# A change to a kernel

A Trainium2 kernel in raw Bass. Each change is traced through the code before it is run; then its result is given, and at the end why.

## The inputs

From the reference program:

~~~python
kernel_name = 'mk_flamingo_gated_d1_seqx_r4_f62d6f'
~~~

The reference program's inputs, by name, type and shape:

~~~text
x: float32 [16, 100, 512]
ctx_2048: float32 [16, 361, 512]
mask_BxS2_bf1: bool [16, 361]
g_xattn: float32 [1]
g_ffn: float32 [1]
L0_xattn_Wq: float32 [512, 512]
L0_xattn_Wk: float32 [512, 128]
L0_xattn_Wv: float32 [512, 128]
L0_xattn_Wo: float32 [512, 512]
L0_ffn_w_gate: float32 [2048, 512]
L0_ffn_w_up: float32 [2048, 512]
L0_ffn_w_down: float32 [512, 2048]
L0_ffn_ln_weight: float32 [2048]
~~~

## The kernel

This version passes the check below. Parts that the changes do not touch are left out, as marked.

~~~python
from contextlib import ExitStack
import concourse.bass as bass
from concourse import mybir
F32 = mybir.dt.float32
F32R = mybir.dt.float32r
BF16 = mybir.dt.bfloat16
U8 = mybir.dt.uint8
U16 = mybir.dt.uint16
ALU = mybir.AluOpType
ACT = mybir.ActivationFunctionType
AX_X = mybir.AxisListType.X
P = 128
B, SQ, D = 16, 100, 512
SK = 361
SKP = SK + 1
CT_BUFS = 3
G, HPG, DH = 4, 4, 32
H = G * HPG
HQ = HPG * SQ
C = D // P
CTW = C * SK + 1
F = 2048
FC = F // P
NJ = F // 512
T = B * SQ
NT, TAIL = T // P, T % P
KT = 121
KT_AT = [0, 120, 240]
KT_USED = [120, 120, 121]
UNITS = len(KT_AT) * G
PAIRS = H // 2
ROWS_S = 3 * DH + 5
ROWS = ROWS_S + 2
XG = 4
WCH = 3 * C
QCH = 1024
QN = WCH * F // QCH
MASKED = float(2 ** 100)
ROUND = float(1.5 * 2 ** 23)
MIDDLE = 2 ** 14
LN_EPS, Q_EPS, RMS_EPS = 1e-5, 1e-5, 1e-6
ABS_EARLY = 4
# ... lines 43 to 57 stand in the diff
    def at(offset, name, shape, dt):
        return nc.alloc_sbuf_tensor_at(name, shape, dt, offset=offset)
    def size(shape, dt):
# ... lines 61 to 64 left out
    def new(name, shape, dt):
        t = at(place[0], name, shape, dt)
        place[0] += size(shape, dt)
        return t
    def over(start, *specs):
        got = []
        for name, shape, dt in specs:
            got.append(at(start, name, shape, dt))
            start += size(shape, dt)
        return got, start
# ... lines 75 to 81 left out
    o_t = new("o_t", [P, HPG, T], F32)
    r_v = place[0]
    v_all = new("v_all", [KT, B, 3 * P], F32)
    r_c = place[0]
    ct = [new(f"ct{i}", [P, CTW], F32) for i in range(CT_BUFS)]
    cth0 = new("cth0", [P, CTW], F32R)
    ctl0 = new("ctl0", [P, CTW], F32R)
    wk_f = new("wk_f", [P, C, P], F32)
    wv_f = new("wv_f", [P, C, P], F32)
    wk_h = new("wk_h", [P, C, P], F32R)
    wk_l = new("wk_l", [P, C, P], F32R)
# ... lines 93 to 101 stand in the diff
    cth, ctl = [cth0, cth1], [ctl0, ctl1]
    end_a = place[0]
    (wq_f, wq_h, wq_l, xh1, abs_a0, abs_a1), e = over(
        r_w, ("wq_f", [P, C, D], F32), ("wq_h", [P, C, D], F32R), ("wq_l", [P, C, D], F32R),
        ("xh1", [P, C, HQ], F32R), ("abs_a0", [P, F], F32), ("abs_a1", [P, F], F32))
    assert e <= r_o
    (k_all,), e = over(r_w, ("k_all", [P, B, 2, SKP], F32R))
# ... lines 109 to 113 left out
    (xl0, xl1, xt0), e = over(r_v, ("xl0", [P, C, HQ], F32R), ("xl1", [P, C, HQ], F32R), ("xt0", [SQ, XG, D], F32))
    assert e <= r_c
    (xh0, xt1), r_x = over(r_p, ("xh0", [P, C, HQ], F32R), ("xt1", [SQ, XG, D], F32))
    assert r_x <= end_a
    xh, xl = [xh0, xh1], [xl0, xl1]
# ... lines 119 to 125 stand in the diff
    assert place[0] <= nc.sbuf_usable_end
    end_all = place[0]
    (aq_f,), e = over(r_x, ("aq_f", [ROWS, G, HQ], F32))
    (mask_u, mask_r), e = over(e, ("mask_u", [B, SK], U8), ("mask_r", [B, SK], F32R))
# ... lines 130 to 139 stand in the diff
        ("act1", [P, 512], F32), ("ident_b", [P, P], BF16))
    assert e <= r_c
    (h, z0, z1, yq, ob0, ob1, sq_junk), e = over(
        r_a, ("h", [P, F], F32), ("z0", [P, F], F32), ("z1", [P, F], F32), ("yq", [P, FC, P], BF16),
        ("ob0", [P, D], F32), ("ob1", [P, D], F32), ("sq_junk", [P, F // 2], F32))
    assert e <= end_all
# ... lines 146 to 167 left out
    q_scratch = nc.dram_tensor("q_scratch", [B, 2, P, HQ], F32, kind="Internal").ap()
    m_scratch = nc.dram_tensor("m_scratch", [B, SK], F32, kind="Internal").ap()
# ... lines 170 to 172 left out
    with ctx:
        def psum(name, shape):
            return ctx.enter_context(nc.psum_tensor(name, shape, F32))
        def sem(name):
            return ctx.enter_context(nc.semaphore(name))
        bank = [psum(f"bank{i}", [P, 512]) for i in range(4)]
        wide = [psum(f"wide{i}", [P, 2, 512]) for i in range(2)]
# ... lines 180 to 183 left out
        wo_in = sem("wo_in")
# ... lines 185 to 192 left out
        wo_high, wo_low = sem("wo_high"), sem("wo_low")
# ... lines 194 to 205 left out
        quant_loaded = [sem(f"quant_loaded{i}") for i in range(2)]
        quant_step, quant_done = sem("quant_step"), sem("quant_done")
        ct_in = [sem(f"ct_in{i}") for i in range(CT_BUFS)]
# ... lines 209 to 220 stand in the diff
        xb_in = [sem(f"xb_in{i}") for i in range(2)]
        oh_ready, ol_ready, wo_done = sem("oh_ready"), sem("ol_ready"), sem("wo_done")
        x1_ready, ln_step, f_rstd_set = sem("x1_ready"), sem("ln_step"), sem("f_rstd_set")
# ... lines 224 to 234 left out
        def pairs_loop(eng, first, count, step):
            with eng.Fori(0, count // 2) as i:
                for j in range(2):
                    step(i * 2 + (first + j), (first + j) % 2, i + (first + j) // 2)
        def abs_buffer(n):
# ... lines 240 to 249 stand in the diff
            pairs_loop(eng, 3, 6, step)
            for t, rows in ((9, (P, P, P)), (10, (P, P, TAIL)), (11, (P, TAIL, 0)), (12, (TAIL, 0, 0))):
                step(t, t % 2, t // 2, *rows)
        block = ctx.enter_context(nc.Block())
        @block.sync
        def _(sp):
# ... lines 256 to 272 left out
            sp.dma_start(m_scratch, mask_r[:, :].bitcast(F32)).then_inc(mask_stored, 16)
            def store_q(s):
                sp.wait_ge(qh_ready, (s + 1) * HPG)
                sp.wait_ge(ql_ready, (s + 1) * HPG)
# ... lines 277 to 279 left out
            def load_ct(b):
# ... lines 281 to 283 left out
                sp.dma_start(ct[b % CT_BUFS][:, 0:C * SK], ctx_t[b].rearrange("(p c) s -> p (c s)", p=P)).then_inc(ct_in[b % CT_BUFS], 16)
            for s in range(B // XG):
                store_q(s)
                if s == 0:
# ... lines 288 to 346 stand in the diff
            def ffn_step(t, par, turn):
                load_xb(t + 2, par)
                store_out(t, par)
            pairs_loop(sp, 0, 10, ffn_step)
            load_xb(12, 0, TAIL)
# ... lines 352 to 357 left out
        def _(pool):
            def passed():
                pool.sem_inc(pool_passed, 1)
            def x_rstd(s, par, turn):
                pool.wait_ge(mv_done, (s + 1) * XG)
                passed()
                nc.gpsimd.tensor_scalar(var_eps[par][0:SQ, :], mv[par][0:SQ, 1:2 * XG:2], LN_EPS, None, ALU.add).then_inc(var_set, 1)
                pool.wait_ge(var_set, s + 1)
                nc.gpsimd.tensor_tensor(rstd[par][0:SQ, :], var_eps[par][0:SQ, :],
                                        minus_half[0:SQ, :].broadcast_to([SQ, XG]), ALU.pow).then_inc(rstd_set, 1)
# ... lines 368 to 372 left out
            pool.wait_ge(q_done, B // XG * HPG)
            def load_quant(n):
                nc.gpsimd.dma_start(quant_in[n % 2][:, :], w_ffn[n // 2, :, n % 2 * QCH:(n % 2 + 1) * QCH]).then_inc(quant_loaded[n % 2], 16)
            def quantise(n):
                buf = quant_in[n % 2][:, :]
                pool.wait_ge(quant_loaded[n % 2], (n // 2 + 1) * 16)
                nc.gpsimd.tensor_scalar(buf, buf, w_scale[:, n // 8:n // 8 + 1], ROUND, ALU.mult, ALU.add).then_inc(quant_step, 1)
                pool.wait_ge(quant_step, n * 2 + 1)
# ... lines 381 to 387 stand in the diff
                    load_quant(n + 2)
            load_quant(0)
            load_quant(1)
            for n in range(QN):
# ... lines 392 to 398 left out
            def o_low(t, rows=P):
                pool.wait_ge(oh_ready, t + 1)
                nc.gpsimd.tensor_tensor(ol[:, :, 0:rows], o_t[:, :, bass.ds(t * P, rows)], oh[:, :, 0:rows].bitcast(F32),
                                        ALU.subtract).then_inc(ol_ready, 1)
            def weigh(t, par, blocks, rows=P):
                for j in blocks:
# ... lines 405 to 408 left out
                    nc.gpsimd.tensor_tensor(z[par][0:rows, c], h[0:rows, c], lnw[0:rows, c], ALU.mult).then_inc(z_done, 1)
# ... lines 410 to 415 left out
            def keep_x1(t, par, turn, rows=P):
                pool.wait_ge(x1_ready, t + 1)
                if not (isinstance(t, int) and t < 2):
                    pool.wait_ge(out_stored[par], turn * 16)
# ... lines 420 to 436 left out
        def _(act):
            def copy_high(dst, src, scale=1.0):
                return nc.scalar.activation(dst, src, ACT.Identity, scale=scale)
# ... lines 440 to 468 left out
            copy_high(wk_h[:, :, :], wk_f[:, :, :]).then_inc(wk_high, 1)
# ... lines 470 to 483 left out
            def split_ctx(b):
# ... lines 485 to 487 left out
                copy_high(cth[b % 2][:, :], ct[b % CT_BUFS][:, :]).then_inc(cth_ready, 1)
            def ctx_step(b):
# ... lines 490 to 495 left out
                copy_high(v_all[:, b, :], bank[2 + b % 2][0:KT, 0:3 * P]).then_inc(v_ready, 1)
                act.wait_ge(k_done, b + 1)
                copy_high(k_all[:, b, 0, :], bank[b % 2][:, 0:SKP]).then_inc(kh_ready, 1)
# ... lines 499 to 502 left out
            load_abs(ABS_EARLY)
            split_ctx(0)
# ... lines 505 to 527 stand in the diff
                if not (isinstance(b, int) and b == 0):
                    act.wait_ge(o_ready, b)
                nc.scalar.activation(log_sum[:, :], sum_kept[:, :], ACT.Ln).then_inc(log_ready, 1)
            def inverse_sums(b):
                act.wait_ge(log_ready, b + 1)
                nc.scalar.activation(inv_sum[:, :], log_sum[:, :], ACT.Exp, scale=-1.0).then_inc(inv_ready, 1)
            def o_high(t, rows=P):
                if isinstance(t, int) and t < 2:
                    act.wait_ge(o_ready, 2 if t == 0 else B)
                if not (isinstance(t, int) and t == 0):
                    act.wait_ge(wo_done, t)
                copy_high(oh[:, :, 0:rows], o_t[:, :, bass.ds(t * P, rows)]).then_inc(oh_ready, 1)
            def xq_round(t, rows=P):
                act.wait_ge(scales_ready, t + 1)
                if not (isinstance(t, int) and t == 0):
                    act.wait_ge(xq_turned, t)
                nc.scalar.activation(xq_f[0:rows, :], xd[0:rows, :], ACT.Identity, bias=round_mid[0:rows],
                                     scale=f_s[0:rows]).then_inc(xq_rounded, 1)
            def xq_out(t, rows=P):
                act.wait_ge(xq_turned, t + 1)
# ... lines 548 to 579 stand in the diff
                if j == 0:
                    act.wait_ge(c_ready, t * 3 + 1)
                act.wait_ge(gu_done, t * NJ + (j + 1))
                if not (isinstance(t, int) and t == 0 and j < 2):
                    act.wait_ge(h_done, t * NJ + (j - 1))
                nc.scalar.activation(silu_g[j % 2][0:rows, :], wide[j % 2][0:rows, 0, :], ACT.Silu,
# ... lines 586 to 609 left out
            def ffn_step(t, par, turn, rows=P, ahead=P, ahead2=P):
                behind = not (isinstance(t, int) and t == 0)
# ... lines 612 to 634 left out
        def _(dve):
# ... lines 636 to 643 left out
            nc.vector.memset(ct[2][:, C * SK:CTW], 0.0).then_inc(pads_set, 1)
            def stats_x(s, par):
                if s > 0:
                    dve.wait_ge(x_in[par], 16 * ((s + 1) // 2))
                for k in range(XG):
                    if s == 0:
                        dve.wait_ge(x_first[k], 16)
                    nc.vector.bn_stats(bn6[par][0:SQ, 6 * k:6 * k + 6], xt[par][:, k, :]).then_inc(bn_done, 1)
                for k in range(XG):
                    dve.wait_ge(bn_done, XG * s + k + 1)
                    nc.vector.bn_aggr(mv[par][0:SQ, 2 * k:2 * k + 2], bn6[par][0:SQ, 6 * k:6 * k + 6]).then_inc(mv_done, 1)
            def norm_x(s, par):
                dve.wait_ge(rstd_set, s + 1)
                for k in range(XG):
                    nc.vector.tensor_scalar(xt[par][:, k, :], xt[par][:, k, :], mv[par][0:SQ, 2 * k:2 * k + 1],
                                            rstd[par][0:SQ, k:k + 1], ALU.subtract, ALU.mult).then_inc(xn_ready, 1)
            def x_low(s):
                for c in range(C):
                    dve.wait_ge(xh_ready, s * C + c + 1)
                    nc.vector.tensor_tensor(xl[s % 2][:, c, :], bank[c][:, 0:HQ], xh[s % 2][:, c, :].bitcast(F32), ALU.subtract).then_inc(xl_ready, 1)
            def q_low(s, heads):
                for h in heads:
                    dve.wait_ge(qh_ready, s * HPG + h + 1)
                    nc.vector.scalar_tensor_tensor(
                        out=qhl[s % 2][:, :, 1, h * SQ:(h + 1) * SQ], in0=bank4[h][:, 0:HQ].rearrange("p (b q) -> p b q", b=XG),
# ... lines 669 to 675 stand in the diff
            norm_x(0, 0)
            dve.wait_ge(wq_high, 1)
            nc.vector.tensor_tensor(wq_l[:, :, :], wq_f[:, :, :], wq_h[:, :, :].bitcast(F32), ALU.subtract).then_inc(wq_low, 1)
# ... lines 679 to 682 left out
            nc.vector.tensor_scalar(mask_r[:, :], mask_u[:, :], -1.0, MASKED, ALU.add, ALU.mult).then_inc(mask_set, 1)
            dve.wait_ge(wk_high, 1)
            nc.vector.tensor_tensor(wk_l[:, :, :], wk_f[:, :, :], wk_h[:, :, :].bitcast(F32), ALU.subtract).then_inc(wk_low, 1)
# ... lines 686 to 694 left out
            def ctx_low(b):
                dve.wait_ge(cth_ready, b + 1)
                nc.vector.tensor_tensor(ctl[b % 2][:, :], ct[b % CT_BUFS][:, :], cth[b % 2][:, :].bitcast(F32), ALU.subtract).then_inc(ctl_ready, 1)
            def ctx_step(b):
# ... lines 699 to 701 left out
                nc.vector.tensor_tensor(k_all[:, b, 1, :], bank[b % 2][:, 0:SKP], k_all[:, b, 0, :].bitcast(F32), ALU.subtract).then_inc(kl_ready, 1)
            def weight_sums():
                dve.wait_ge(abs_done, WCH)
                nc.vector.tensor_reduce(w_sum, w_abs.rearrange("p (m c) -> p m c", m=3), AX_X, ALU.add).then_inc(wstat, 1)
            def weight_scales():
                dve.wait_ge(w_total, 1)
                nc.vector.tensor_scalar(w_mean, wide[1][:, 1, 0:3], 1.0 / (D * F), Q_EPS, ALU.mult, ALU.max).then_inc(wstat, 1)
                dve.wait_ge(wstat, 2)
                nc.vector.reciprocal(w_scale, w_mean).then_inc(w_scale_set, 1)
                nc.vector.tensor_scalar(w_g, w_mean[:, 0:1], 1.0 / 127.0, None, ALU.mult).then_inc(wstat, 1)
                nc.vector.tensor_scalar(w_u, w_mean[:, 1:2], 1.0 / 127.0, None, ALU.mult).then_inc(wstat, 1)
                dve.wait_ge(gate_done, 1)
# ... lines 714 to 720 stand in the diff
                if b == 1:
                    constant_rows()
                if b == SCORES_STEP - 2:
                    weight_sums()
                if b == SCORES_STEP - 1:
                    weight_scales()
# ... lines 727 to 744 stand in the diff
                    dve.wait_ge(inv_ready, b + 1)
                    nc.vector.tensor_tensor(log_sum[:, :], sum_kept[:, :], inv_sum[:, :], ALU.mult).then_inc(newton_step, 1)
                elif step == 1:
                    dve.wait_ge(newton_step, b * 2 + 1)
                    nc.vector.scalar_tensor_tensor(out=log_sum[:, :], in0=log_sum[:, :], scalar=2.0, in1=inv_sum[:, :],
                                                   op0=ALU.subtract, op1=ALU.mult).then_inc(newton_step, 1)
                else:
                    dve.wait_ge(newton_step, b * 2 + 2)
# ... lines 753 to 770 stand in the diff
                dve.wait_ge(xb_in[par], turn * 16 + 16)
                if not (isinstance(t, int) and t < 2):
                    dve.wait_ge(x1_kept, t - 1)
                product = wide[0][:, 0, :] if isinstance(t, int) and t == 0 else bank[0][:, :]
                nc.vector.scalar_tensor_tensor(out=x1[par][r, :], in0=product[r, :], scalar=gate_t[r, 0:1], in1=xb[par][r, :],
                                               op0=ALU.mult, op1=ALU.add).then_inc(x1_ready, 1)
# ... lines 777 to 783 left out
            def center(t, par, rows=P):
# ... lines 785 to 788 left out
                nc.vector.tensor_scalar(xd[r, :], x1[par][r, :], f_mv[r, 0:1], None, ALU.subtract).then_inc(xd_ready, 1)
            def xd_largest(t, rows=P):
                r = slice(0, rows)
                dve.wait_ge(xd_ready, t + 1)
                nc.vector.tensor_reduce(f_am[r], xd[r, :], AX_X, ALU.max, apply_absolute_value=True).then_inc(scale_step, 1)
            def xq_scales(t, par, rows=P):
# ... lines 795 to 797 left out
                nc.vector.tensor_scalar(f_amc[r], f_am[r], f_rstd[r], Q_EPS, ALU.mult, ALU.max).then_inc(scale_step, 1)
                dve.wait_ge(scale_step, t * 3 + 2)
                nc.vector.reciprocal(f_inv[r], f_amc[r]).then_inc(scale_step, 1)
                nc.vector.tensor_scalar(f_cg[par][r], f_amc[r], w_g[r], None, ALU.mult).then_inc(c_ready, 1)
                dve.wait_ge(scale_step, t * 3 + 3)
                nc.vector.tensor_scalar(f_s[r], f_inv[r], f_rstd[r], 127.0, ALU.mult, ALU.mult).then_inc(scales_ready, 1)
            def h_factors(t, par, rows=P):
                r = slice(0, rows)
                nc.vector.tensor_scalar(f_c[par][r], f_amc[r], w_u[r], None, ALU.mult).then_inc(c_ready, 1)
# ... lines 807 to 820 left out
            def mean_square(t, par, rows=P):
# ... lines 822 to 826 left out
                nc.vector.tensor_reduce(f_zm[r], f_zmax[r], AX_X, ALU.max).then_inc(rms_step, 1)
            def h_scales(t, par, rows=P):
# ... lines 829 to 831 left out
                nc.vector.tensor_scalar(f_f[r], f_r[r], f_c[par][r], None, ALU.mult).then_inc(rms_step, 1)
                dve.wait_ge(rms_step, n + 2)
                nc.vector.tensor_scalar(f_ym[r], f_zm[r], f_f[r], Q_EPS, ALU.mult, ALU.max).then_inc(rms_step, 1)
                dve.wait_ge(rms_step, n + 3)
                nc.vector.reciprocal(f_yi[r], f_ym[r]).then_inc(rms_step, 1)
                nc.vector.tensor_scalar(f_dq[par][r], f_ym[r], w_dg[r], None, ALU.mult).then_inc(dq_ready, 1)
                dve.wait_ge(rms_step, n + 4)
                nc.vector.tensor_scalar(f_qs[par][r], f_yi[r], f_f[r], 127.0, ALU.mult, ALU.mult).then_inc(qs_ready, 1)
            def second_sublayer(t, par, rows=P):
# ... lines 841 to 843 left out
                nc.vector.scalar_tensor_tensor(out=ob[par][r, :], in0=bank[1][r, :], scalar=f_dq[par][r], in1=ob[par][r, :],
                                               op0=ALU.mult, op1=ALU.add).then_inc(out_ready, 1)
            def ffn_step(t, par, turn, rows=P, ahead=P, ahead2=P):
# ... lines 847 to 861 left out
                largest(t, par, 1, rows)
                mean_square(t, par, rows)
# ... lines 864 to 871 stand in the diff
            x1_mean_var(0)
            center(0, 0)
# ... lines 874 to 880 stand in the diff
            second_sublayer(12, 0, TAIL)
        @block.tensor
        def _(pe):
            def three_pass(dst, pairs):
                last = len(pairs) * 3 - 1
                n = 0
                for (ah, al), (bh, bl) in pairs:
                    for a, b in ((ah, bh), (al, bh), (ah, bl)):
                        mm = nc.tensor.matmul(dst, a, b, start=(n == 0), stop=(n == last))
                        n += 1
                return mm
            def turn_x(s):
                for c in range(C):
                    for k in range(XG):
# ... lines 895 to 898 left out
                        mm = nc.tensor.transpose(bank[c][:, k * SQ:(k + 1) * SQ], xt[s % 2][:, k, c * P:(c + 1) * P], ident[0:SQ, 0:SQ])
                    mm.then_inc(xt_done, 1)
            def project_q(s, heads):
# ... lines 902 to 904 left out
                for h in heads:
                    if s > 0:
                        pe.wait_ge(ql_ready, HPG * (s - 1) + h + 1)
# ... lines 908 to 917 left out
            def ctx_step(b):
                tile = ct[b % CT_BUFS]
                pe.wait_ge(ct_in[b % CT_BUFS], 16 * (b // CT_BUFS + 1))
                if b >= 2:
                    pe.wait_ge(v_ready, b - 1)
                for kt, k0 in enumerate(KT_AT):
                    for c in range(C):
                        mm = nc.tensor.matmul(bank[2 + b % 2][0:KT, kt * P:(kt + 1) * P], tile[:, c * SK + k0:c * SK + k0 + KT],
                                              wv_f[:, c, :], start=(c == 0), stop=(c == C - 1))
                mm.then_inc(v_done, 1)
# ... lines 928 to 930 left out
                three_pass(bank[b % 2][:, 0:SKP], [((wk_h[:, c, :], wk_l[:, c, :]),
                                                    (cth[b % 2][:, c * SK:c * SK + SKP], ctl[b % 2][:, c * SK:c * SK + SKP]))
                                                   for c in range(C)]).then_inc(k_done, 1)
            def weight_totals():
# ... lines 935 to 1007 stand in the diff
                ctx_step(b)
                if b == SCORES_STEP - 1:
# ... lines 1010 to 1021 stand in the diff
                    pe.wait_ge(wo_low, 1)
                    pe.wait_ge(s_maxed, B * PAIRS)
                else:
                    pe.wait_ge(x1_ready, t)
                dst = wide[0][:, 0, :] if isinstance(t, int) and t == 0 else bank[0][:, :]
                three_pass(dst[0:rows, :], [((oh[:, h, 0:rows], ol[:, h, 0:rows]), (wo_h[:, h, :], wo_l[:, h, :]))
                                                for h in range(HPG)]).then_inc(wo_done, 1)
            def turn_xq(t, rows=P):
# ... lines 1030 to 1033 left out
                if isinstance(t, int) and t == 0:
                    pe.wait_ge(nm_ready, B)
                    pe.wait_ge(ident_set, 1)
                low = xq_f[:, :].bitcast(BF16)
                for c in range(C):
                    mm = nc.tensor.transpose(dst[:, c * P:c * P + rows], low[0:rows, 2 * c * P:2 * (c + 1) * P:2], ident_b[0:rows, 0:rows])
                mm.then_inc(xq_turned, 1)
            def gate_up(t, blocks, rows=P):
                for j in blocks:
                    if j == 0:
                        pe.wait_ge(xq_ready, t + 1)
                    if not (isinstance(t, int) and t == 0 and j < 2):
                        pe.wait_ge(h_done, t * NJ + (j - 1))
                    for m in range(2):
                        for c in range(C):
                            mm = nc.tensor.matmul(wide[j % 2][0:rows, m, :], xq[:, c, 0:rows],
                                                  w_q[:, m * C + c, 512 * j:512 * j + 512], start=(c == 0), stop=(c == C - 1))
                    mm.then_inc(gu_done, 1)
            def turn_y(t, par, n, rows=P):
# ... lines 1053 to 1055 left out
                for k in range(8):
                    f0 = 2 * (8 * n + k) * P
                    mm = nc.tensor.transpose(dst[:, k * P:k * P + rows], low[0:rows, f0:f0 + 2 * P:2], ident_b[0:rows, 0:rows])
                mm.then_inc(y_turned, 1)
            def down(t, n, rows=P):
# ... lines 1061 to 1063 left out
                for k in range(8 * n, 8 * n + 8):
                    mm = nc.tensor.matmul(bank[1][0:rows, :], yq[:, k, 0:rows], w_q[:, 2 * C + k // 4, (k % 4) * D:(k % 4 + 1) * D],
                                          start=(k == 0), stop=(k == FC - 1))
                if n == 1:
# ... lines 1068 to 1075 stand in the diff
                gate_up(t, (2,), rows)
                if behind:
                    turn_y(t - 1, 1 - par, 0)
                gate_up(t, (3,), rows)
                if behind:
                    turn_y(t - 1, 1 - par, 1)
                    down(t - 1, 0)
                if ahead:
# ... lines 1084 to 1096 stand in the diff
            down(12, 0, TAIL)
            down(12, 1, TAIL)
def _constants():
# ... lines 1100 to 1110 left out
    return rows_q.reshape(5, G, HQ), rows_k.reshape(7, G, SKP), np.eye(P, dtype=np.float32)
def kernel(x, ctx_2048, mask_BxS2_bf1, g_xattn, g_ffn, L0_xattn_Wq, L0_xattn_Wk, L0_xattn_Wv, L0_xattn_Wo,
# ... lines 1113 to 1121 left out
    gate_up = [np.asarray(w).T.reshape(C, P, F) for w in (L0_ffn_w_gate, L0_ffn_w_up)]
# ... lines 1123 to 1141 left out
~~~

## The check

Each version is built for the chip and then run in the instruction-level simulator with its race detector on. The run must end, and the outputs must be finite and agree with the reference within bounds. A version can fail by a data race, a semaphore race, a deadlock, NaN or inf, wrong values, a read of memory that it has not written, or a refusal by the build. The simulator fills memory that was never written with NaN and refuses most reads of bytes that still belong to an earlier tile.

## Change 1, to the kernel above

~~~diff
--- before.py
+++ after.py
@@ -43,15 +43,21 @@
 ABS_STEP = 1
 SCORES_STEP = 12
 SCORES_EACH = PAIRS // (B - SCORES_STEP)
-QK_STEPS = [6, 9, 11]
+QK_STEPS = {6: 0, 9: 1, 11: 3}
+SLOTS = 4
+LATE_SLOT = 2
+STEPS = B + 2
 STORED_K = 2 * SKP * 4
 QUANT_BYTES = QCH * 2
-OLD_PAIRS = 3
-NORMALISE_BEHIND = [1, 2, 3]
-BEHIND = {0: [("s", 1)], 1: [("v", 2)], 2: [("s", 2)],
-          3: [("t", 0), ("t", 1)], 4: [("t", 2), ("t", 3)], 5: [("t", 4), ("t", 5), ("v", 0), ("t", 6)],
-          6: [("t", 7), ("s", 0), ("t", 8)], 7: [("t", 9), ("v", 1), ("t", 10), ("t", 11)]}
-UNITS_OLD = sum(kind == "t" for u in range(OLD_PAIRS) for kind, _ in BEHIND[u])
+NORMALISE_BEHIND = {3: (0, 1), 5: (2,)}
+BEHIND = {0: [("t", 2, 4), ("t", 2, 5), ("pv", 2, 0), ("turn", 1, 0), ("t", 2, 6), ("t", 2, 7)],
+          1: [("t", 2, 8)],
+          2: [("t", 2, 9), ("t", 2, 10)],
+          3: [("t", 2, 11), ("pv", 2, 1)],
+          4: [("t", 1, 0)],
+          5: [("t", 1, 1), ("t", 1, 2), ("pv", 2, 2)],
+          6: [("t", 1, 3)],
+          7: []}
 def flamingo_block(nc, x, ctx_t, mask, gates, wq, wk, wv, wo, w_ffn, ln_w, alibi_q, alibi_k, eye, out):
     base = (nc.sbuf_base + 31) // 32 * 32
     place = [base]
@@ -93,9 +99,9 @@
     r_i = place[0]
     quant_in = [new(f"quant_in{i}", [P, QCH], F32) for i in range(2)]
     r_a = place[0]
-    qs = [new(f"qs{i}", [ROWS, G, HQ], F32R) for i in range(3)]
-    ks = [new(f"ks{i}", [ROWS, G, SKP], F32R) for i in range(3)]
-    v_slot = [new(f"v_slot{i}", [KT, 3 * P], F32) for i in range(3)]
+    (qs_late, ks_late), r_wo = over(r_c, ("qs_late", [ROWS, G, HQ], F32R), ("ks_late", [ROWS, G, SKP], F32R))
+    qs = [qs_late if i == LATE_SLOT else new(f"qs{i}", [ROWS, G, HQ], F32R) for i in range(SLOTS)]
+    ks = [ks_late if i == LATE_SLOT else new(f"ks{i}", [ROWS, G, SKP], F32R) for i in range(SLOTS)]
     r_p = place[0]
     p_t = new("p_t", [KT, UNITS, HQ], F32)
     (cth1, ctl1), e = over(r_p, ("cth1", [P, CTW], F32R), ("ctl1", [P, CTW], F32R))
@@ -119,7 +125,7 @@
     xt = [xt0, xt1]
     nm_q = new("nm_q", [SQ, 2 * H], F32R)
     nm_t = new("nm_t", [2 * H, SQ], F32R)
-    row_max = new("row_max", [SQ, H], F32)
+    row_max = [new(f"row_max{i}", [SQ, H], F32) for i in range(2)]
     inv_sum = new("inv_sum", [P, HQ], F32)
     sum_kept = new("sum_kept", [P, HQ], F32)
     log_sum = new("log_sum", [P, HQ], F32)
@@ -130,10 +136,12 @@
     assert e <= end_all
     (ak_f,), e = over(r_i, ("ak_f", [ROWS, G, SKP], F32))
     assert e <= r_a
-    (wo_f, wo_h, wo_l, lnw, oh, ol), e = over(
-        r_c, ("wo_f", [P, HPG, D], F32), ("wo_h", [P, HPG, D], F32R), ("wo_l", [P, HPG, D], F32R),
-        ("lnw", [P, F], F32), ("oh", [P, HPG, P], F32R), ("ol", [P, HPG, P], F32R))
+    (wo_f, wo_h, wo_l), e = over(
+        r_wo, ("wo_f", [P, HPG, D], F32), ("wo_h", [P, HPG, D], F32R), ("wo_l", [P, HPG, D], F32R))
     assert e <= r_i
+    (oh, ol), e = over(r_wo, ("oh", [P, HPG, P], F32R), ("ol", [P, HPG, P], F32R))
+    (lnw,), e = over(r_c, ("lnw", [P, F], F32))
+    assert e <= r_wo
     (xb0, xb1, x1_0, x1_1, xd, xq_f, xq, act0, act1, ident_b), e = over(
         r_v, ("xb0", [P, D], F32), ("xb1", [P, D], F32), ("x1_0", [P, D], F32), ("x1_1", [P, D], F32),
         ("xd", [P, D], F32), ("xq_f", [P, D], F32), ("xq", [P, C, P], BF16), ("act0", [P, 512], F32),
@@ -209,12 +217,11 @@
         cth_ready, ctl_ready = sem("cth_ready"), sem("ctl_ready")
         k_done, v_done, v_ready = sem("k_done"), sem("v_done"), sem("v_ready")
         kh_ready, kl_ready = sem("kh_ready"), sem("kl_ready")
-        qk_in = [sem(f"qk_in{i}") for i in range(3)]
-        v_in = [sem(f"v_in{i}") for i in range(3)]
+        qk_in = [sem(f"qk_in{i}") for i in range(SLOTS)]
         s_done, s_maxed = sem("s_done"), sem("s_maxed")
         nm_split, nm_turned, nm_ready, nm_in = sem("nm_split"), sem("nm_turned"), sem("nm_ready"), sem("nm_in")
         st_done, exp_done = sem("st_done"), sem("exp_done")
-        pv_value, pv_done, o_ready = sem("pv_value"), sem("pv_done"), sem("o_ready")
+        pv_done, o_ready = sem("pv_done"), sem("o_ready")
         log_ready, inv_ready, newton_step = sem("log_ready"), sem("inv_ready"), sem("newton_step")
         o_copied = sem("o_copied")
         lnw_in = sem("lnw_in")
@@ -240,10 +247,8 @@
             return n % 2 if n < ABS_EARLY else 2 + n % 2
         def abs_count(n):
             return (n if n < ABS_EARLY else n - ABS_EARLY) // 2 + 1
-        def triples_loop(eng, first, count, step):
-            with eng.Fori(0, count // 3) as i:
-                for j in range(3):
-                    step(i * 3 + (first + j), (first + j) % 3, i + (first + j) // 3)
+        def qk_count(b):
+            return 96 * (b // SLOTS + 1) + (48 if b % SLOTS == LATE_SLOT else 0)
         def ffn_steps(eng, step):
             for t in range(3):
                 step(t, t % 2, t // 2)
@@ -288,59 +293,55 @@
                     sp.wait_ge(pads_set, 1)
                 if s < CT_BUFS:
                     load_ct(s)
-            def load_qk(b, slot):
-                q, n = q_scratch[bass.ds(b, 1)], "o t (d g) n -> (o t d) g n"
+            def load_qk(b):
+                slot = b % SLOTS
+                q, n = q_scratch[b:b + 1], "o t (d g) n -> (o t d) g n"
                 for rows, src in ((qs[slot][0:2 * DH], q), (qs[slot][2 * DH:3 * DH], q[:, 0:1])):
                     sp.dma_start(rows.bitcast(F32), src.rearrange(n, g=G)).then_inc(qk_in[slot], 16)
                 for third, part in enumerate((0, 0, 1)):
                     sp.dma_start(ks[slot][DH * third:DH * (third + 1)].bitcast(F32),
-                                 k_all[:, bass.ds(b, 1), part, :].rearrange("p o n -> p (o n)").bitcast(F32)).then_inc(qk_in[slot], 16)
+                                 k_all[:, b, part, :].bitcast(F32)).then_inc(qk_in[slot], 16)
                 sp.dma_start(ks[slot][100:101, :, 0:SK].bitcast(F32),
-                             m_scratch[bass.ds(b, 1)].rearrange("(o g) n -> o g n", g=1).broadcast_to([1, G, SK])).then_inc(qk_in[slot], 16)
-            def load_v(b, slot):
-                sp.dma_start(v_slot[slot][:, :], v_all[:, bass.ds(b, 1), :].rearrange("p o n -> p (o n)")).then_inc(v_in[slot], 16)
+                             m_scratch[b:b + 1].rearrange("(o g) n -> o g n", g=1).broadcast_to([1, G, SK])).then_inc(qk_in[slot], 16)
             for b in range(B):
                 if b + CT_BUFS < B:
                     load_ct(b + CT_BUFS)
                 if b in QK_STEPS:
-                    i = QK_STEPS.index(b)
+                    i = QK_STEPS[b]
                     if i == 0:
                         sp.wait_ge(mask_stored, 16)
                         sp.wait_ge(alibi_set, 6)
                         for k in range(2):
                             sp.wait_ge(q_stored[k], 16 * (B // 2))
                     sp.wait_ge(kl_ready, i + 1)
-                    sp.wait_ge(v_ready, i + 1)
-                    load_qk(i, i)
-                    load_v(i, i)
+                    load_qk(i)
             sp.wait_ge(kl_ready, B)
-            sp.wait_ge(v_ready, B)
+            for rows, to, start in (((96, 101), qs_late, qs[0]), ((96, 100), ks_late, ks[0]), ((101, 103), ks_late, ks[0])):
+                sp.dma_start(to[rows[0]:rows[1]].bitcast(F32), start[rows[0]:rows[1]].bitcast(F32)).then_inc(qk_in[LATE_SLOT], 16)
+            load_qk(LATE_SLOT)
             sp.dma_start(wo_f[:, :, :], wo).then_inc(wo_in, 16)
-            sp.dma_start(lnw[:, :], ln_w.rearrange("(a n) -> a n", a=1).broadcast_to([P, F])).then_inc(lnw_in, 16)
-            def store_max(b, slot):
+            def store_max(b):
                 sp.wait_ge(nm_ready, b + 1)
                 for part in range(2):
-                    sp.dma_start(qs[slot][ROWS_S + part:ROWS_S + part + 1, :, :].bitcast(F32).rearrange("p g (h q) -> p (g h) q", h=HPG),
+                    sp.dma_start(qs[b % SLOTS][ROWS_S + part:ROWS_S + part + 1, :, :].bitcast(F32).rearrange("p g (h q) -> p (g h) q", h=HPG),
                                  nm_t[H * part:H * part + H, :].bitcast(F32)).then_inc(nm_in, 16)
-            def attention_step(b, slot, turn):
-                store_max(b - 1, (slot + 2) % 3)
-                if not (isinstance(b, int) and (b == 1 or b + 1 >= B)):
+            def attention_step(b):
+                store_max(b - 1)
+                if 2 <= b < B - 2:
                     sp.wait_ge(st_done, (b - 1) * UNITS)
-                    load_qk(b + 1, (slot + 1) % 3)
-                    sp.wait_ge(pv_done, (b - 1) * 3)
-                    load_v(b + 1, (slot + 1) % 3)
-            attention_step(1, 1, 0)
-            triples_loop(sp, 2, 12, attention_step)
-            for b in range(14, B):
-                attention_step(b, b % 3, b // 3)
-            sp.wait_ge(v_in[(B - 1) % 3], 16 * ((B - 1) // 3 + 1))
+                    load_qk(b + 2)
             def load_xb(t, par, rows=P):
                 if not (isinstance(t, int) and t < 2):
                     sp.wait_ge(x1_ready, t - 1)
                 sp.dma_start(xb[par][0:rows, :], x_rows[bass.ds(t * P, rows)]).then_inc(xb_in[par], 16)
-            load_xb(0, 0)
-            load_xb(1, 1)
-            attention_step(B, B % 3, B // 3)
+            for b in range(1, B + 1):
+                attention_step(b)
+                if b == 14:
+                    sp.wait_ge(pv_done, 36)
+                    load_xb(0, 0)
+                    load_xb(1, 1)
+            sp.wait_ge(st_done, (B - 1) * UNITS)
+            sp.dma_start(lnw[:, :], ln_w.rearrange("(a n) -> a n", a=1).broadcast_to([P, F])).then_inc(lnw_in, 16)
             def store_out(t, par, rows=P):
                 sp.wait_ge(out_ready, t + 1)
                 sp.dma_start(out_rows[bass.ds(t * P, rows)], ob[par][0:rows, :]).then_inc(out_stored[par], 16)
@@ -381,7 +382,7 @@
                 nc.gpsimd.tensor_scalar(buf, buf, ROUND + 1.0, ROUND - 1.0, ALU.min, ALU.max).then_inc(quant_step, 1)
                 pool.wait_ge(quant_step, n * 2 + 2)
                 b = min((QUANT_BYTES * (n + 1) - 1) // STORED_K, B - 1)
-                pool.wait_ge(qk_in[b % 3], 96 * (b // 3 + 1))
+                pool.wait_ge(qk_in[b % SLOTS], qk_count(b))
                 nc.gpsimd.tensor_scalar(w_q[:, n // 2, n % 2 * QCH:(n % 2 + 1) * QCH], buf, -ROUND, 1.0, ALU.add, ALU.mult).then_inc(quant_done, 1)
                 if n + 2 < QN:
                     pool.wait_ge(quant_done, n + 1)
@@ -505,23 +506,23 @@
             act.wait_ge(q_done, B // XG * HPG)
             for b in range(B):
                 ctx_step(b)
-            def exps(b, units, first=False):
+            def exps(b, *units):
                 for j in units:
                     act.wait_ge(st_done, b * UNITS + (j + 1))
-                    if j % G == 0 and not first:
+                    if j % G == 0 and b > 0:
                         act.wait_ge(pv_done, b * 3 - (2 - j // G))
                     nc.scalar.activation(p_t[:, j, :], bank[j % 2][0:KT, 0:HQ], ACT.Exp).then_inc(exp_done, 1)
-            def turned_max(b, first=False):
+            def turned_max(b):
                 act.wait_ge(nm_turned, b + 1)
-                if not first:
+                if b > 0:
                     act.wait_ge(nm_in, b * 32)
                 copy_high(nm_t[:, :], wide[1][0:2 * H, 0, 400:400 + SQ]).then_inc(nm_ready, 1)
             def keep_pv(b):
                 act.wait_ge(pv_done, b * 3 + 3)
-                if not (isinstance(b, int) and b == 0):
+                if b > 0:
                     act.wait_ge(newton_step, b * 2 - 1)
                 nc.scalar.activation(sum_kept[:, :], bank[3][:, 0:HQ], ACT.Identity).then_inc(o_copied, 1)
-                nc.scalar.activation(o_t[:, :, bass.ds(b * SQ, SQ)], bank[2][:, 0:HQ].rearrange("p (h q) -> p h q", h=HPG),
+                nc.scalar.activation(o_t[:, :, b * SQ:(b + 1) * SQ], bank[2][:, 0:HQ].rearrange("p (h q) -> p h q", h=HPG),
                                      ACT.Identity).then_inc(o_copied, 1)
             def log_sums(b):
                 act.wait_ge(o_copied, b * 2 + 1)
@@ -548,32 +549,36 @@
                 turned = (wide[1][:, 0, :] if isinstance(t, int) and t == 0 else bank[2][:, :]).bitcast(U16)
                 nc.scalar.activation(xq[:, :, 0:rows], turned[:, 0:C * P].rearrange("p (c n) -> p c n", c=C)[:, :, 0:rows],
                                      ACT.Identity, bias=minus_mid).then_inc(xq_ready, 1)
-            late, early = range(UNITS - UNITS_OLD, UNITS), range(UNITS - UNITS_OLD)
-            turned_max(0, first=True)
-            exps(0, early, first=True)
-            turned_max(1)
-            exps(0, late, first=True)
-            keep_pv(0)
-            exps(1, early)
-            act.wait_ge(wo_in, 16)
-            copy_high(wo_h[:, :, :], wo_f[:, :, :]).then_inc(wo_high, 1)
             def attention_step(b):
-                turned_max(b - 1)
-                exps(b - 2, late)
-                log_sums(b - 3)
-                inverse_sums(b - 3)
-                keep_pv(b - 2)
-                exps(b - 1, early)
-            with act.Fori(3, B) as b:
+                if b >= 2:
+                    exps(b - 2, 4, 5)
+                if b >= 3:
+                    log_sums(b - 3)
+                    inverse_sums(b - 3)
+                if b <= B:
+                    turned_max(b - 1)
+                if b == B + 1:
+                    xq_round(0)
+                if b >= 2:
+                    exps(b - 2, 6, 7)
+                if b == B + 1:
+                    xq_out(0)
+                if b >= 2:
+                    exps(b - 2, 8, 9, 10, 11)
+                if b <= B:
+                    exps(b - 1, 0, 1, 2)
+                if b >= 2:
+                    keep_pv(b - 2)
+                if b <= B:
+                    exps(b - 1, 3)
+            for b in range(1, STEPS):
                 attention_step(b)
-            o_high(0)
-            attention_step(B)
-            exps(B - 1, late)
-            log_sums(B - 2)
-            inverse_sums(B - 2)
-            xq_round(0)
-            xq_out(0)
-            keep_pv(B - 1)
+                if b == 3:
+                    act.wait_ge(wo_in, 16)
+                    copy_high(wo_h[:, :, :], wo_f[:, :, :]).then_inc(wo_high, 1)
+                if b == B - 2:
+                    act.wait_ge(wo_low, 1)
+                    o_high(0)
             log_sums(B - 1)
             inverse_sums(B - 1)
             def silu(t, par, j, rows=P):
@@ -669,7 +674,7 @@
                         scalar=float(DH) ** -0.5, in1=qhl[s % 2][:, :, 0, h * SQ:(h + 1) * SQ].bitcast(F32),
                         op0=ALU.mult, op1=ALU.subtract).then_inc(ql_ready, 1)
             def constant_rows():
-                for i in range(3):
+                for i in (0, 1, 3):
                     nc.vector.tensor_copy(qs[i][96:101, :, :], aq_f[96:101, :, :]).then_inc(alibi_set, 1)
                     nc.vector.tensor_copy(ks[i][96:103, :, :], ak_f[96:103, :, :]).then_inc(alibi_set, 1)
             stats_x(0, 0)
@@ -714,7 +719,7 @@
                 nc.vector.tensor_scalar(w_dg, w_mean[:, 2:3], gate_t[:, 1:2], 1.0 / 127.0, ALU.mult, ALU.mult).then_inc(wstat, 1)
             def largest_scores(b, u):
                 dve.wait_ge(s_done, b * PAIRS + (u + 1))
-                nc.vector.tensor_reduce(row_max[:, 2 * u:2 * u + 2], wide[u % 2][0:SQ, :, 0:SK], AX_X, ALU.max).then_inc(s_maxed, 1)
+                nc.vector.tensor_reduce(row_max[b % 2][:, 2 * u:2 * u + 2], wide[u % 2][0:SQ, :, 0:SK], AX_X, ALU.max).then_inc(s_maxed, 1)
             ctx_low(0)
             for b in range(B):
                 ctx_step(b)
@@ -727,18 +732,13 @@
                 if b >= SCORES_STEP:
                     for u in range(SCORES_EACH):
                         largest_scores(0, (b - SCORES_STEP) * SCORES_EACH + u)
-            def maxima(b, among=()):
-                for u in range(PAIRS):
-                    largest_scores(b, u)
-                    if u in among:
-                        normalise(b - 3, among.index(u))
-            def split_max(b, first=False):
+            def split_max(b):
                 dve.wait_ge(s_maxed, b * PAIRS + PAIRS)
-                if not first:
+                if b > 0:
                     dve.wait_ge(nm_turned, b)
-                nc.vector.tensor_scalar(nm_q[:, 0:H], row_max[:, :], -1.0, None, ALU.mult).then_inc(nm_split, 1)
+                nc.vector.tensor_scalar(nm_q[:, 0:H], row_max[b % 2][:, :], -1.0, None, ALU.mult).then_inc(nm_split, 1)
                 dve.wait_ge(nm_split, b * 2 + 1)
-                nc.vector.scalar_tensor_tensor(out=nm_q[:, H:2 * H], in0=row_max[:, :], scalar=-1.0,
+                nc.vector.scalar_tensor_tensor(out=nm_q[:, H:2 * H], in0=row_max[b % 2][:, :], scalar=-1.0,
                                                in1=nm_q[:, 0:H].bitcast(F32), op0=ALU.mult, op1=ALU.subtract).then_inc(nm_split, 1)
             def normalise(b, step):
                 if step == 0:
@@ -753,18 +753,17 @@
                     o = o_t[:, :, bass.ds(b * SQ, SQ)]
                     nc.vector.scalar_tensor_tensor(out=o, in0=o, scalar=-1.0, in1=log_sum[:, :].rearrange("p (h q) -> p h q", h=HPG),
                                                    op0=ALU.mult, op1=ALU.mult).then_inc(o_ready, 1)
-            split_max(0, first=True)
-            maxima(1)
-            split_max(1)
-            def attention_step(b):
-                maxima(b, NORMALISE_BEHIND if not (isinstance(b, int) and b < 3) else ())
+            split_max(0)
+            for b in range(1, B):
+                for u in range(PAIRS):
+                    largest_scores(b, u)
+                    if b >= 3:
+                        for step in NORMALISE_BEHIND.get(u, ()):
+                            normalise(b - 3, step)
                 split_max(b)
-            attention_step(2)
-            attention_step(3)
-            dve.wait_ge(wo_high, 1)
-            nc.vector.tensor_tensor(wo_l[:, :, :], wo_f[:, :, :], wo_h[:, :, :].bitcast(F32), ALU.subtract).then_inc(wo_low, 1)
-            with dve.Fori(4, B) as b:
-                attention_step(b)
+                if b == 4:
+                    dve.wait_ge(wo_high, 1)
+                    nc.vector.tensor_tensor(wo_l[:, :, :], wo_f[:, :, :], wo_h[:, :, :].bitcast(F32), ALU.subtract).then_inc(wo_low, 1)
             def residual(t, par, turn, rows=P):
                 r = slice(0, rows)
                 dve.wait_ge(wo_done, t + 1)
@@ -864,8 +863,6 @@
                 if not (isinstance(t, int) and t == 0):
                     second_sublayer(t - 1, 1 - par)
                 h_scales(t, par, rows)
-            for step in range(3):
-                normalise(B - 3, step)
             residual(0, 0, 0)
             x1_stats(0, 0)
             nc.vector.tensor_copy(ident_b[:, :], ident[:, :]).then_inc(ident_set, 1)
@@ -874,7 +871,7 @@
             xd_largest(0)
             xq_scales(0, 0)
             h_factors(0, 0)
-            for b in (B - 2, B - 1):
+            for b in range(B - 3, B):
                 for step in range(3):
                     normalise(b, step)
             ffn_steps(dve, ffn_step)
@@ -935,73 +932,56 @@
                 pe.wait_ge(wstat, 1)
                 pe.wait_ge(ql_ready, B // XG * HPG)
                 nc.tensor.matmul(wide[1][:, 1, 0:3], ones_all[:, :], w_sum, start=True, stop=True).then_inc(w_total, 1)
-            def scores(b, slot, turn, u, first):
+            def scores(b, u):
                 if u == 0:
-                    pe.wait_ge(qk_in[slot], turn * 96 + 96)
-                if first and u == 1:
+                    pe.wait_ge(qk_in[b % SLOTS], qk_count(b))
+                if b == 0 and u == 1:
                     pe.wait_ge(w_scale_set, 1)
-                if not (first and u < 2):
+                if b > 0 or u > 1:
                     pe.wait_ge(s_maxed, b * PAIRS + (u - 1))
-                if u == 1 and not first:
+                if b > 0 and u == 1:
                     pe.wait_ge(nm_ready, b)
                 for k in range(2):
                     g, h = divmod(2 * u + k, HPG)
-                    mm = nc.tensor.matmul(wide[u % 2][0:SQ, k, 0:SKP], qs[slot][0:ROWS_S, g, h * SQ:(h + 1) * SQ],
-                                          ks[slot][0:ROWS_S, g, :], start=True, stop=True)
+                    mm = nc.tensor.matmul(wide[u % 2][0:SQ, k, 0:SKP], qs[b % SLOTS][0:ROWS_S, g, h * SQ:(h + 1) * SQ],
+                                          ks[b % SLOTS][0:ROWS_S, g, :], start=True, stop=True)
                 mm.then_inc(s_done, 1)
-            def scores_t(b, slot, j, first):
+            def scores_t(b, j):
                 kt, g = divmod(j, G)
                 if j == 0:
                     pe.wait_ge(nm_in, b * 32 + 32)
-                    if first:
+                    if b == 0:
                         pe.wait_ge(v_ready, B)
                         pe.wait_ge(kl_ready, B)
-                if not (first and j < 2):
+                if b > 0 or j > 1:
                     pe.wait_ge(exp_done, b * UNITS + (j - 1))
-                nc.tensor.matmul(bank[j % 2][0:KT, 0:HQ], ks[slot][:, g, KT_AT[kt]:KT_AT[kt] + KT], qs[slot][:, g, :],
+                nc.tensor.matmul(bank[j % 2][0:KT, 0:HQ], ks[b % SLOTS][:, g, KT_AT[kt]:KT_AT[kt] + KT], qs[b % SLOTS][:, g, :],
                                  start=True, stop=True).then_inc(st_done, 1)
-            def values(b, slot, kt, turn, first):
+            def values_and_sums(b, kt):
                 n = KT_USED[kt]
                 pe.wait_ge(exp_done, b * UNITS + G * (kt + 1))
-                if kt == 0:
-                    pe.wait_ge(v_in[slot], turn * 16 + 16)
-                    if not first:
-                        pe.wait_ge(o_copied, b * 2)
+                if kt == 0 and b > 0:
+                    pe.wait_ge(o_copied, b * 2)
                 for g in range(G):
-                    mm = nc.tensor.matmul(bank[2][32 * g:32 * g + 32, 0:HQ],
-                                          v_slot[slot][0:n, kt * P + DH * g:kt * P + DH * (g + 1)],
-                                          p_t[0:n, kt * G + g, :], start=(kt == 0), stop=(kt == 2), tile_position=(0, 32 * g))
-                mm.then_inc(pv_value, 1)
-            def sums(b, kt):
-                n = KT_USED[kt]
+                    nc.tensor.matmul(bank[2][32 * g:32 * g + 32, 0:HQ], v_all[0:n, b, kt * P + DH * g:kt * P + DH * (g + 1)],
+                                     p_t[0:n, kt * G + g, :], start=(kt == 0), stop=(kt == 2), tile_position=(0, 32 * g))
                 for g in range(G):
                     mm = nc.tensor.matmul(bank[3][32 * g:32 * g + 32, 0:HQ], ones_keys[0:n, :], p_t[0:n, kt * G + g, :],
                                           start=(kt == 0), stop=(kt == 2), tile_position=(0, 32 * g))
                 mm.then_inc(pv_done, 1)
-            def turn_maxima(b, first=False):
+            def turn_maxima(b):
                 pe.wait_ge(nm_split, b * 2 + 2)
-                if not first:
-                    pe.wait_ge(nm_ready, b)
                 nc.tensor.transpose(wide[1][0:2 * H, 0, 400:400 + SQ], nm_q[:, :].bitcast(F32), ident[0:SQ, 0:SQ]).then_inc(nm_turned, 1)
-            def behind(b, slot, turn, u):
-                old = 2 if u < OLD_PAIRS else 1
-                if isinstance(b, int) and not 0 <= b - old < B:
-                    return
-                first = isinstance(b, int) and b == old
-                slot_before = (slot - old) % 3
-                turn_before = turn - (1 if slot < old else 0)
-                for kind, n in BEHIND[u]:
+            def behind(b, u):
+                for kind, old, n in BEHIND[u]:
+                    if not 0 <= b - old < B:
+                        continue
                     if kind == "t":
-                        scores_t(b - old, slot_before, n, first)
-                    elif kind == "v":
-                        values(b - old, slot_before, n, turn_before, first)
+                        scores_t(b - old, n)
+                    elif kind == "pv":
+                        values_and_sums(b - old, n)
                     else:
-                        sums(b - old, n)
-            def attention_step(b, slot, turn):
-                for u in range(PAIRS):
-                    scores(b, slot, turn, u, isinstance(b, int) and b == 0)
-                    behind(b, slot, turn, u)
-                turn_maxima(b, isinstance(b, int) and b == 0)
+                        turn_maxima(b - old)
             pe.wait_ge(wk_low, 1)
             pe.wait_ge(pads_set, 1)
             for b in range(B):
@@ -1010,12 +990,11 @@
                     weight_totals()
                 if b >= SCORES_STEP:
                     for u in range(SCORES_EACH):
-                        scores(0, 0, 0, (b - SCORES_STEP) * SCORES_EACH + u, True)
-            turn_maxima(0, True)
-            for b in range(1, 3):
-                attention_step(b, b, 0)
-            triples_loop(pe, 3, 12, attention_step)
-            attention_step(15, 0, 5)
+                        scores(0, (b - SCORES_STEP) * SCORES_EACH + u)
+            for b in range(1, B):
+                for u in range(PAIRS):
+                    scores(b, u)
+                    behind(b, u)
             def attention_out(t, rows=P):
                 pe.wait_ge(ol_ready, t + 1)
                 if isinstance(t, int) and t == 0:
@@ -1068,8 +1047,9 @@
                     mm.then_inc(down_done, 1)
             def ffn_step(t, par, turn, rows=P, ahead=P, ahead2=P):
                 behind = not (isinstance(t, int) and t == 0)
-                gate_up(t, (0, 1), rows)
-                if not behind:
+                if behind:
+                    gate_up(t, (0, 1), rows)
+                else:
                     pe.wait_ge(exp_done, B * UNITS)
                 if ahead:
                     attention_out(t + 1, ahead)
@@ -1084,13 +1064,25 @@
                     turn_xq(t + 1, ahead)
                 if behind:
                     down(t - 1, 1)
+            behind(B, 0)
             attention_out(0)
-            for u in range(PAIRS):
-                behind(B, B % 3, B // 3, u)
+            for u in range(1, PAIRS):
+                behind(B, u)
+            pe.wait_ge(quant_done, QN)
+            scores_t(B - 1, 4)
+            scores_t(B - 1, 5)
+            values_and_sums(B - 1, 0)
+            scores_t(B - 1, 6)
+            scores_t(B - 1, 7)
             turn_xq(0)
-            for u in range(OLD_PAIRS):
-                behind(B + 1, (B + 1) % 3, (B + 1) // 3, u)
-            pe.wait_ge(quant_done, QN)
+            scores_t(B - 1, 8)
+            scores_t(B - 1, 9)
+            values_and_sums(B - 1, 1)
+            gate_up(0, (0,))
+            scores_t(B - 1, 10)
+            scores_t(B - 1, 11)
+            gate_up(0, (1,))
+            values_and_sums(B - 1, 2)
             ffn_steps(pe, ffn_step)
             turn_y(12, 0, 0, TAIL)
             turn_y(12, 0, 1, TAIL)
~~~

### Trace

1. Hunks in order.
- Constants: SLOTS 4, slot 2 late, steps {6:0, 9:1, 11:3}, new `BEHIND`.
- Layout: `qs_late`/`ks_late` at `r_c`, `v_slot` gone, `wo_*` at `r_wo`, `oh`/`ol` over `wo_f`, `lnw` over the late slot, two `row_max`.
- Semaphores: `v_in` and `pv_value` gone, four `qk_in`, `qk_count`.
- SP: late copies and loads, `load_xb` after `pv_done` 36, `lnw` last.
- Pool: a new `qk_in` wait.
- ACT, DVE, PE: attention unrolled; `turn_maxima` moves behind scores u=0; the PE tail interleaves `gate_up(0, ...)`.

2. Space. `qs` is 6400 bytes and `ks` 5792, so `r_wo = r_c + 12192`. The three `wo` tiles add 24576, giving 36768. `r_i - r_c` is five 5792-byte tiles plus four of 2048, 37152 as printed, so `assert e <= r_i` holds with 384 bytes left. `lnw` takes 8192, below 12192. `r_a` holds three `qs`, three `ks` and `p_t` (55776 bytes) against 36864 for the `h` overlay. The region shrinks by 4608 and grows by 64. The asserts hold.

3. Does the late slot overwrite live `ct`? SP passes `kl_ready, B` first. That DVE op follows the last K matmuls, which follow the V matmuls on PE, and `ctx_low` precedes it. Every reader of `ct` and `wk` has ended.

4. Semaphore counts. A load is 2+3+1 DMAs = 96. Slot 2 has three extra copies, 48, so `qk_count(2)=144`, `qk_count(6)=240`, `qk_count(14)=432`. Loads are 0, 1, 3, 2, then b+2 for b=2..13, that is 4..15. `load_qk(b + 2)` waits `st_done (b-1)*12`: batch b-2, the same slot, is finished. `alibi_set` 6 = three slots times two. Counts agree.

5. Is every byte of the late slot written? `qs_late`: rows 0-95 loaded, 96-100 copied, 101-102 from `store_max(2)`. `ks_late`: rows 0-95, 96-99, 101-102, and row 100 only by `ks[slot][100:101, :, 0:SK]`. Slots 0, 1, 3 got column 361 of row 100 from `ak_f`; slot 2 does not. `scores` reads `ks[...][0:ROWS_S, g, :]`, which includes row 100, column 361. Those bytes lie at 7844, 9292, 10740 and 12188 past `r_c`, inside `ct1` (5792..11584) and `ct2` (11584 on, byte 604), at elements that `load_ct` filled. They hold finite context values, and the ct load is ordered before by PE's `ct_in` waits. The value enters only output column 361. `largest_scores` reads `0:SK`, and `scores_t` ends at 240+121=361 exclusive. The numbers are unharmed. What remains is whether the simulator treats this manual alias as another tile's data; the Trainium skill does not say.

6. `v_all` is now read until batch 15, while `xb0`..`ident_b` lie over it. They span 17664 bytes; at 1536 a batch that reaches batch 11. `sp.wait_ge(pv_done, 36)` covers batches 0..11. `x1`, `xd` and `ident_b` come after `wo_done` 1, issued after batch 13's values. `xq` and `act` are later. The first V read waits `v_ready, B`. Ordered.

7. Step b, middle trip b=5. PE: s0, t(3,4), t(3,5), pv(3,0), turn(4), t(3,6), t(3,7), s1, t(3,8), s2, t9, t10, s3, t11, pv(3,1), s4, t(4,0), s5, t(4,1), t(4,2), pv(3,2), s6, t(4,3), s7. ACT: exps(3,4,5), logs(2), turned_max(4), exps(3,6..11), exps(4,0..2), keep_pv(3), exps(4,3). t(4,2) needs exp 49 and ACT gives it without pv(3,2); keep_pv(3) then waits pv 12, which follows t(4,2). t(4,3) needs exp 50, units 0 and 1. keep_pv(3) needs newton 5, from `normalise(2, 0)` after `largest_scores(5,3)`. No cycle.

8. The turn: removed `nm_ready` in `turn_maxima`. Turn(b-1) follows scores(b-1,1), which waited `nm_ready, b-1`, so the previous read of `wide[1]` is over. `nm_split` follows all maxima of b-1, so bank `wide[1]` is quiet. Scores(b,1) waits `nm_ready, b`. First trip b=1: turn(0) precedes scores(1,1). `row_max[b%2]` keeps batch b-1 intact; the use two batches back was finished before `nm_turned`.

9. `keep_pv` reads banks 2 and 3 after `pv_done`, on the last sums matmul. Does that cover the value matmuls with no increment? The TensorE page says matmuls complete in program order, so it does. pv(b,0) waits `o_copied, b*2` before overwriting.

10. `wo`: ACT copies high at b=3, DVE low at b=4, neither needed by the other's attention step. `o_high(0)` at b=14 waits `wo_low` before writing `oh` over `wo_f`. `lnw` waits `st_done` 180; in step 16, t(14,11) at u=3 precedes t(15,0) at u=4, so slot 2 is free.

11. Tail. behind(16,0) issues turn(15); attention_out(0) waits all maxima, and Pool's `o_low(0)` has `oh` from b=14. ACT's keep_pv(14) waits newton 27, now after `h_factors(0, 0)`. That DVE chain needs `wo_done` 1, `xb` and Pool's rstd; Pool's order is left out, but the prior version already finished it before the last batches' normalises. ACT step 17: exps(15,4,5), logs(14) on o_ready 14, xq_round, exps(6,7), xq_out. PE: t4, t5, pv0 on o_copied 30, t6, t7, turn_xq, t8. t7 needs six exps of batch 15 and has them. No deadlock.

12. `gate_up(0, (0,))` precedes t(15,10). Could `h` overwrite `qs3` early? Silu(0,0) is on ACT behind exps(15,11) and keep_pv(15), which waited `pv_done` 48, so `h` comes later. `wide[0]` was read by residual before `xq_ready`; `wide[1]` block 1 follows `xq_ready`. `quant_done, QN` is waited before either. `ffn_step(0)` skips blocks 0 and 1 and waits all exps before bank 0.

13. Pool's wait covers k_all batch b by `qk_count(b)`; n=23 gives b=15, whose load is issued at SP step 13. Pool then reaches `o_low`. Consistent.

14. Weighing: no race, cycle or wrong value follows from the printed lines. The riskiest new access for values is `v_all` under `xb`, closed by `sp.wait_ge(pv_done, 36)`. The residual doubt is the unwritten column 361 of `ks_late` row 100: finite and discarded, but stale, so G would be the failure if aliases are policed. A pass is forecast.

Verdict before the run: it passes the check (chance of passing: 73 in 100).

### Result

The version read memory that it had not written, or went out of bounds.

~~~text
RuntimeError: Attempt to read data for sbuf tensor ks_late_68 (id: 25) accessed memory that's potentially conflicting with
  - ct1_57 (line 65, 
~~~

## Trying a fix

Step 5 found this fault: the read of ks_late_68 conflicting with ct1_57 matches `scores` reading row 100, column 361, where ct1 bytes remain for groups 0 to 2. The text is cut after ct1. The repair must write that column before `scores(2, 0)`; one ordered contiguous copy avoids a four-byte strided DMA.

~~~diff
--- before.py
+++ after.py
@@ -249,5 +249,5 @@
             return (n if n < ABS_EARLY else n - ABS_EARLY) // 2 + 1
         def qk_count(b):
-            return 96 * (b // SLOTS + 1) + (48 if b % SLOTS == LATE_SLOT else 0)
+            return 96 * (b // SLOTS + 1) + (32 if b % SLOTS == LATE_SLOT else 0)
         def ffn_steps(eng, step):
             for t in range(3):
@@ -317,6 +317,7 @@
                     load_qk(i)
             sp.wait_ge(kl_ready, B)
-            for rows, to, start in (((96, 101), qs_late, qs[0]), ((96, 100), ks_late, ks[0]), ((101, 103), ks_late, ks[0])):
+            for rows, to, start in (((96, 101), qs_late, qs[0]), ((96, 103), ks_late, ks[0])):
                 sp.dma_start(to[rows[0]:rows[1]].bitcast(F32), start[rows[0]:rows[1]].bitcast(F32)).then_inc(qk_in[LATE_SLOT], 16)
+            sp.wait_ge(qk_in[LATE_SLOT], 32)
             load_qk(LATE_SLOT)
             sp.dma_start(wo_f[:, :, :], wo).then_inc(wo_in, 16)
~~~

The copy of rows 96 to 102 gives row 100 its column 361, and the wait for 32 orders it before the mask DMA rewrites columns 0 to 360. Two copies and six loads make 128, which `qk_count(2)` now returns. The source row is safe: `kl_ready, B` follows `scores(0, 0)`, which waited for its load, and batch 4 loads later. A fault in the long unrolled tail, hidden so far, is the main risk. Chance of passing: 82 in 100.

The patched version passed the check.

The run confirms that rows 96 to 102 copied whole, the wait for 32 and the total of 128 satisfy the check; the patched version was not run on a chip. The patch cures the fault: column 361 now holds slot 0's constant. It gives up the overlap of the two late copies with `load_qk(LATE_SLOT)`. The new `sp.wait_ge` was not tested alone.

## Why change 1 failed

The rule comes from the check's text: most reads of bytes that still belong to an earlier tile are refused, and here the read by `scores` was, although the value is not used later. Before the change every slot was a tile of its own, and `constant_rows()` wrote `ks[i][96:103, :, :]` in full ahead of the loads. On a chip the stale column holds finite context data, reaches only output column 361, and is dropped.

The trace in hindsight. Step 5 found the exact bytes, tiles and reader, then wrote "The numbers are unharmed" and left open whether the simulator treats the alias as another tile's data. The check's own text points to the answer: it "refuses most reads of bytes that still belong to an earlier tile", and names no exception for values later discarded. Step 14 then ranked a certain refusal below a pass.

The missing write was visible in the diff. The edit to `(0, 1, 3)` took slot 2 out of `constant_rows()`, and the three late copies that replaced it left out row 100 of `ks_late`, where `load_qk` writes only `0:SK`.

Step 12 is right by ACT's order that silu(0,0) stands behind exps(15,11) and keep_pv(15). Its question names the wrong tile, though: `h` covers only the first 8192 bytes past `r_a`, which are `qs[0]` and part of `qs[1]`, while `qs[3]` starts at 12800, under `z0`. The conclusion is unaffected. Step 13's "n=23 gives b=15" holds: 24 times 2048 is 49152, less one, over 2896 is 16, capped at 15.

The trace named no second fault, and the patched version's pass shows none.

To carry over. When a buffer is moved onto bytes of an older tile, check that every element an operand reads is written under the new name, pad columns included, even where the result is discarded.
